# A change to a kernel

A Trainium2 kernel in Tile for eight cores. Each change is traced through the code before it is run; then its result is given, and at the end why.

## The reference

~~~python
import numpy as np
import jax
import jax.numpy as jnp
def _softmax(x, axis=-1):
    return jax.nn.softmax(x, axis=axis)
def _gelu(x):
    return jax.nn.gelu(x, approximate=True)
def _silu(x):
    return jax.nn.silu(x)
def _sigmoid(x):
    return jax.nn.sigmoid(x)
def _layernorm(x, axis=-1, eps=1e-05):
    m = jnp.mean(x, axis=axis, keepdims=True)
    v = jnp.var(x, axis=axis, keepdims=True)
    return (x - m) / jnp.sqrt(v + eps)
def _scatter_add(tgt, idx, src, axis=0):
    return tgt.at[idx].add(src)
def _segment_sum(src, seg, n):
    return jax.ops.segment_sum(src, seg, n)
kernel_name = 'mk_sandwich_d1_jaxref_r8_29403e'
def setup_float32(seed: int=0):
    np.random.seed(seed)
    _w = jnp.asarray
    def _L0_attn_setup():
        import jax, jax.numpy as jnp
        import numpy as np
        import math
        B, L, D, H = (32, 64, 512, 32)
        HD = D // H
        key = jax.random.key(0)
        ks = jax.random.split(key, 9)
        s = 1.0 / math.sqrt(D)
        return {'x': jax.random.normal(ks[0], (B, L, D), jnp.float32), 'Wq': jax.random.normal(ks[1], (D, D), jnp.float32) * s, 'bq': jax.random.normal(ks[2], (D,), jnp.float32) * s, 'Wk': jax.random.normal(ks[3], (D, D), jnp.float32) * s, 'bk': jax.random.normal(ks[4], (D,), jnp.float32) * s, 'Wv': jax.random.normal(ks[5], (D, D), jnp.float32) * s, 'bv': jax.random.normal(ks[6], (D,), jnp.float32) * s, 'Wo': jax.random.normal(ks[7], (D, D), jnp.float32) * s, 'bo': jax.random.normal(ks[8], (D,), jnp.float32) * s}
    _L0_attn_in = _L0_attn_setup()
    def _L0_ffn_setup():
        import jax, jax.numpy as jnp
        import numpy as np
        THRESH_FACTOR = 0.7
        def _bitlinear(x, w, scale):
            w_abs = jnp.abs(w)
            thr = jnp.mean(w_abs) * THRESH_FACTOR
            wq = jnp.sign(w) * (w_abs > thr).astype(w.dtype)
            w_scaled = wq * scale
            return jnp.einsum('bsd,od->bso', x, w_scaled)
        key = jax.random.key(0)
        k1, k2, k3, k4 = jax.random.split(key, 4)
        dim, hidden = (512, 2048)
        x = jax.random.normal(k1, (2, 256, dim), dtype=jnp.float32)
        gate_w = jax.random.normal(k2, (hidden, dim), dtype=jnp.float32) / np.sqrt(dim)
        up_w = jax.random.normal(k3, (hidden, dim), dtype=jnp.float32) / np.sqrt(dim)
        down_w = jax.random.normal(k4, (dim, hidden), dtype=jnp.float32) / np.sqrt(hidden)
        return {'x': x, 'gate_w': gate_w, 'gate_scale': jnp.ones((hidden, 1), jnp.float32), 'up_w': up_w, 'up_scale': jnp.ones((hidden, 1), jnp.float32), 'down_w': down_w, 'down_scale': jnp.ones((dim, 1), jnp.float32)}
    _L0_ffn_in = _L0_ffn_setup()
    _d = {'L0_attn_x': _L0_attn_in['x'], 'L0_attn_Wq': _L0_attn_in['Wq'], 'L0_attn_bq': _L0_attn_in['bq'], 'L0_attn_Wk': _L0_attn_in['Wk'], 'L0_attn_bk': _L0_attn_in['bk'], 'L0_attn_Wv': _L0_attn_in['Wv'], 'L0_attn_bv': _L0_attn_in['bv'], 'L0_attn_Wo': _L0_attn_in['Wo'], 'L0_attn_bo': _L0_attn_in['bo'], 'L0_ffn_gate_w': _L0_ffn_in['gate_w'], 'L0_ffn_gate_scale': _L0_ffn_in['gate_scale'], 'L0_ffn_up_w': _L0_ffn_in['up_w'], 'L0_ffn_up_scale': _L0_ffn_in['up_scale'], 'L0_ffn_down_w': _L0_ffn_in['down_w'], 'L0_ffn_down_scale': _L0_ffn_in['down_scale']}
    _x0 = _d['L0_attn_x']
    _d['L0_attn_x'] = jax.random.normal(jax.random.fold_in(jax.random.key(0), 1), (2, 512, 512), dtype=_x0.dtype)
    del _x0
    return _d
def reference_float32(L0_attn_x, L0_attn_Wq, L0_attn_bq, L0_attn_Wk, L0_attn_bk, L0_attn_Wv, L0_attn_bv, L0_attn_Wo, L0_attn_bo, L0_ffn_gate_w, L0_ffn_gate_scale, L0_ffn_up_w, L0_ffn_up_scale, L0_ffn_down_w, L0_ffn_down_scale):
    def _L0_attn_ref(x, Wq, bq, Wk, bk, Wv, bv, Wo, bo):
        import jax, jax.numpy as jnp
        import numpy as np
        import math
        B, L, D, H = (32, 64, 512, 32)
        HD = D // H
        b, l, d = x.shape
        h, hd = (H, HD)
        q = (x @ Wq.T + bq).reshape(b, l, h, hd).transpose(0, 2, 1, 3)
        k = (x @ Wk.T + bk).reshape(b, l, h, hd).transpose(0, 2, 1, 3)
        v = (x @ Wv.T + bv).reshape(b, l, h, hd).transpose(0, 2, 1, 3)
        scores = jnp.einsum('bhqd,bhkd->bhqk', q, k) / math.sqrt(hd)
        causal = jnp.tril(jnp.ones((l, l), bool))
        scores = jnp.where(causal, scores, -jnp.inf)
        att = jax.nn.softmax(scores, axis=-1)
        out = jnp.einsum('bhqk,bhkd->bhqd', att, v)
        out = out.transpose(0, 2, 1, 3).reshape(b, l, d)
        return out @ Wo.T + bo
    def _L0_ffn_ref(x, gate_w, gate_scale, up_w, up_scale, down_w, down_scale):
        import jax, jax.numpy as jnp
        import numpy as np
        THRESH_FACTOR = 0.7
        def _bitlinear(x, w, scale):
            w_abs = jnp.abs(w)
            thr = jnp.mean(w_abs) * THRESH_FACTOR
            wq = jnp.sign(w) * (w_abs > thr).astype(w.dtype)
            w_scaled = wq * scale
            return jnp.einsum('bsd,od->bso', x, w_scaled)
        gate = _bitlinear(x, gate_w, gate_scale)
        up = _bitlinear(x, up_w, up_scale)
        hidden = jax.nn.silu(gate) * up
        out = _bitlinear(hidden, down_w, down_scale)
        return out
    x = L0_attn_x
    x = x + _layernorm(_L0_attn_ref(_layernorm(x, axis=-1), L0_attn_Wq, L0_attn_bq, L0_attn_Wk, L0_attn_bk, L0_attn_Wv, L0_attn_bv, L0_attn_Wo, L0_attn_bo), axis=-1)
    x = x + _layernorm(_L0_ffn_ref(_layernorm(x, axis=-1), L0_ffn_gate_w, L0_ffn_gate_scale, L0_ffn_up_w, L0_ffn_up_scale, L0_ffn_down_w, L0_ffn_down_scale), axis=-1)
    return x
_drawn_inputs = setup_float32
def setup_float32(seed=0):
    import zlib
    import numpy as np
    out = dict(_drawn_inputs(seed))
    spreads = {'L0_ffn_gate_scale': (1.0, 0.2),
     'L0_ffn_up_scale': (1.0, 0.2),
     'L0_ffn_down_scale': (1.0, 0.2)}
    factors = {}
    for name, (base, spread) in spreads.items():
        noise = np.random.default_rng([zlib.crc32(name.encode()), seed]).standard_normal(out[name].shape)
        drawn = base * np.exp(spread * noise) if base else spread * noise
        out[name] = jnp.asarray(drawn.astype(out[name].dtype))
    for name, factor in factors.items():
        out[name] = (out[name] * factor).astype(out[name].dtype)
    return out
def setup_inputs():
    return {k: jnp.asarray(v).astype(jnp.bfloat16) for k, v in setup_float32(0).items()}
def reference(**inputs):
    out = reference_float32(**{k: v.astype(jnp.float32) for k, v in inputs.items()})
    return jax.tree.map(lambda v: v.astype(jnp.bfloat16), out)
~~~

## The kernel

This version passes the check below. Parts that the changes do not touch are left out, as marked.

~~~python
import concourse.bass as bass
from concourse import mybir
from concourse.replica_groups import CoreAddress, get_dma_mask_from_physical, logical_to_physical_core_id
BF = mybir.dt.bfloat16
F32 = mybir.dt.float32
I32 = mybir.dt.int32
ET = mybir.EngineType
ALU = mybir.AluOpType
ACTF = mybir.ActivationFunctionType
AX = mybir.AxisListType
RG = [list(range(8))]
ALL = ("core_a", "core_b", "hbm")
HG = ("core_b", "hbm")
BIG = -1.0e30
SAFE = 75.0
def input_shard_spec():
    return {
        "L0_attn_x": (None, ALL, None),
        "L0_attn_Wq": (HG, None), "L0_attn_bq": (HG,),
        "L0_attn_Wk": (HG, None), "L0_attn_bk": (HG,),
        "L0_attn_Wv": (HG, None), "L0_attn_bv": (HG,),
        "L0_attn_Wo": (ALL, None),
        "L0_ffn_gate_w": (ALL, None),
        "L0_ffn_up_w": (ALL, None), "L0_ffn_up_scale": (ALL, None),
        "L0_ffn_down_w": (None, ALL),
    }
def kernel(tc, ins, outs):
    nc = tc.nc
    out = outs[0]
    V, A, T, G, S = nc.vector, nc.scalar, nc.tensor, nc.gpsimd, nc.sync
    with (
# ... lines 32 to 34 left out
        tc.psum_pool(name="ps_s", bufs=2) as ps_s,
        tc.psum_pool(name="ps_o", bufs=1) as ps_o,
        tc.psum_pool(name="ps_m", bufs=2) as ps_m,
    ):
        man = tc.manual_schedule(engines={ET.Pool, ET.SP, ET.PE, ET.Activation, ET.DVE})
        man.__enter__()
        x = sb.tile([128, 512], BF, name="x")
        S.dma_start(out=x[:], in_=ins["L0_attn_x"].rearrange("b t d -> (b t) d"))
        A.preload_act_table_set("natural_log_exp_and_others")
        wqkv = sb.tile([128, 3, 512], BF, name="wqkv")
        for i, n in enumerate(("Wk", "Wq", "Wv")):
            S.dma_start(out=wqkv[:, i, :], in_=ins["L0_attn_" + n][:, :])
        gw = sb.tile([128, 2, 512], BF, name="gw")
        S.dma_start(out=gw[:], in_=ins["L0_ffn_gate_w"].rearrange("(t p) d -> p t d", p=128))
        uw = sb.tile([128, 2, 512], BF, name="uw")
        S.dma_start(out=uw[:], in_=ins["L0_ffn_up_w"].rearrange("(t p) d -> p t d", p=128))
        dw = sb.tile([128, 4, 256], BF, name="dw")
        S.dma_start(out=dw[:], in_=ins["L0_ffn_down_w"].rearrange("(t p) d -> p t d", p=128))
        vecs = cp.tile([128, 1], BF, name="vecs")
        with nc.allow_non_contiguous_dma("small vector"):
            S.dma_start(out=vecs[:, 0:1], in_=ins["L0_attn_bq"].rearrange("(p o) -> p o", o=1))
        bvr = cp.tile([1, 4, 128], BF, name="bvr")
        S.dma_start(out=bvr[:], in_=ins["L0_attn_bv"].rearrange("(o r d) -> o r d", o=1, r=1).broadcast_to([1, 4, 128]))
        wo = sb.tile([64, 512], BF, name="wo")
        S.dma_start(out=wo[:], in_=ins["L0_attn_Wo"][:, :])
        gsr = cp.tile([16, 128], BF, name="gsr")
        S.dma_start(out=gsr[:], in_=ins["L0_ffn_gate_scale"].rearrange("(r p) o -> r (p o)", p=128))
        usb = cp.tile([128, 2], BF, name="usb")
        with nc.allow_non_contiguous_dma("small vector"):
            S.dma_start(out=usb[:], in_=ins["L0_ffn_up_scale"].rearrange("(t p) o -> p (t o)", p=128))
        scd = cp.tile([128, 512], BF, name="scd")
        S.dma_start(out=scd[:], in_=ins["L0_ffn_down_scale"].rearrange("h o -> (o h)").partition_broadcast(128))
        bor = cp.tile([1, 512], BF, name="bor")
        S.dma_start(out=bor[:], in_=ins["L0_attn_bo"].rearrange("(o d) -> o d", o=1))
        xh = []
        for h in range(2):
            t = sb.tile([128, 256], BF, name="xh%d" % h)
# ... lines 72 to 75 left out
        idn = cp.tile([128, 128], BF, name="idn")
        G.memset(idn[:], 1.0)
        G.affine_select(out=idn[:], in_=idn[:], compare_op=ALU.is_equal, fill=0.0, base=0,
                        pattern=[[-1, 128]], channel_multiplier=1)
        maskq = cp.tile([128, 128], BF, name="maskq")
# ... lines 81 to 83 left out
        maskk = cp.tile([128, 128], BF, name="maskk")
# ... lines 85 to 87 left out
        fold = cp.tile([128, 128], F32, name="fold")
        epst = cp.tile([128, 1], F32, name="epst")
        V.memset(epst[:], 1e-5)
        zero = cp.tile([128, 1], F32, name="zero")
        V.memset(zero[:], 0.0)
        onef = cp.tile([64, 128], F32, name="onef")
        G.memset(onef[:], 1.0)
        nhalf = cp.tile([128, 1], F32, name="nhalf")
        V.memset(nhalf[:], -0.5)
        onesf = cp.tile([128, 128], F32, name="onesf")
        V.memset(onesf[:], 1.0 / (2048 * 512))
        ones = cp.tile([128, 128], BF, name="ones")
        V.memset(ones[:], 1.0)
        sl = sb.tile([128, 2, 2, 256], BF, name="sl")
        V.memset(sl[:], 0.0)
        dpat = cp.tile([128, 2, 32], BF, name="dpat")
        V.memset(dpat[:], 0.0)
        for a in range(2):
            V.memset(dpat[:, a, 16 * a:16 * a + 16], 1.0)
        vz = sb.tile([128, 4, 4, 2, 32], BF, name="vz")
        V.memset(vz[:], 0.0)
        xg = sb.tile([128, 4, 8, 64], BF, name="xg")
        ms_all = sb.tile([128, 8, 3], F32, name="ms_all")
        og = [sb.tile([128, 8, 32], BF, name="og%d" % h) for h in range(2)]
        wgu = [[sb.tile([128, 8, 4, 128], BF, name="wgu%d%d" % (t, g)) for g in range(2)] for t in range(2)]
        wdn = [sb.tile([128, 8, 512], BF, name="wdn%d" % t) for t in range(2)]
        wot = sb.tile([128, 8, 4, 64], BF, name="wot")
        fin = [sb.tile([128, 8, 256], BF, name="fin%d" % h) for h in range(2)]
# ... lines 116 to 120 left out
        def gather(dst, src):
            n = dst
            nd = len(src.shape) - 1
            ax = " ".join("abc"[:nd])
            s = sem.pop()
            if nd > 1:
                dst = dst.rearrange("p r %s -> p r (%s)" % (ax, ax))
                src = src.rearrange("p %s -> p (%s)" % (ax, ax))
            cc.remote_dma_broadcast_einops(dst, src, remote_sem=s, repeat="R p f -> S p R f")
            cc.wait_inc(s, 16, acquire=[n])
        dm = cp.tile([128, 2, 8, 64], BF, name="dm")
# ... lines 132 to 137 left out
        def residual_moments():
            for h in range(2):
                m = sb.tile([128, 1], F32, name="mvx%d" % h)
                for b in range(2):
                    for d in range(2):
                        r = 64 * d + 32 * b
                        G.tensor_copy(out=m[r:r + 32, :], in_=mv1[64 * b + 32 * h:64 * b + 32 * h + 32, 0:1])
                mvx.append(m)
        def residual(h):
            c = sb.tile([128, 256], F32, name="xc%d" % h)
            G.tensor_scalar(out=c[:], in0=xh[h][:], scalar1=mvx[h][:], scalar2=None, op0=ALU.subtract)
            xc.append(c)
        def stats(src, nm):
            st = wk.tile([src.shape[0], 6], F32, name=nm + "st")
            V.bn_stats(out=st[:], in_=src)
            mv = sb.tile([src.shape[0], 2], F32, name=nm + "mv")
            V.bn_aggr(out=mv[:], in_=st[:])
            return mv
        mv = stats(x[:], "l1")
        pm = cp.tile([128, 2], F32, name="pm")
        V.reduce_sum(out=pm[:], in_=idn[:].rearrange("p (j a d) -> p a j d", j=4, a=2), axis=AX.XY)
        pmq = cp.tile([128, 2], F32, name="pmq")
        V.tensor_scalar(out=pmq[:], in0=pm[:], scalar1=0.25, scalar2=None, op0=ALU.mult)
        hself = cp.tile([128, 8], F32, name="hself")
        V.reduce_sum(out=hself[:], in_=idn[:].rearrange("p (h d) -> p h d", h=8), axis=AX.X)
        hsel = cp.tile([128, 8], BF, name="hsel")
        V.tensor_copy(out=hsel[:], in_=hself[:])
        for d in range(2):
            G.tensor_tensor(out=fold[:, 64 * d:64 * d + 64], in0=idn[:, 0:64], in1=idn[:, 64:128], op=ALU.add)
        lnv = wk.tile([128, 1], F32, name="lnv")
        A.activation(out=lnv[:], in_=mv[:, 1:2], func=ACTF.Ln, bias=epst[:])
        rs1 = wk.tile([128, 1], F32, name="rs1")
        A.activation(out=rs1[:], in_=lnv[:], func=ACTF.Exp, scale=-0.5)
        xn = sb.tile([128, 512], BF, name="xn")
        V.tensor_scalar(out=xn[:], in0=x[:], scalar1=mv[:, 0:1], scalar2=rs1[:], op0=ALU.subtract, op1=ALU.mult)
        wT = sb.tile([128, 3, 4, 128], BF, name="wT")
        def w_transpose(i, cpy):
            tq = ps_m.tile([128, 4, 128], BF, name="tq", tag="m")
            for k in range(4):
                T.transpose(tq[:, k, :], wqkv[:, i, 128 * k:128 * k + 128], idn[:])
            cpy(out=wT[:, i, :, :], in_=tq[:])
        def warm(n, w=512):
            wm = ps_m.tile([128, 512], F32, name="wm", tag="m")
            for _ in range(n):
                T.matmul(wm[:, 0:w], lhsT=idn[:], rhs=wT[:, 0].rearrange("p k c -> p (k c)")[:, 0:w],
                         start=True, stop=True)
        w_transpose(0, A.copy)
        xnt = sb.tile([128, 8, 4, 64], BF, name="xnt")
        tps = [ps_s.tile([128, 3 if i == 0 else 1, 128], BF, name="tp%d" % i, tag="s") for i in range(2)]
        for k in range(4):
            T.transpose(tps[k // 3][:, k % 3, :], xn[:, 128 * k:128 * k + 128], idn[:])
        for b in range(2):
            for i, (cpy, k0, k1) in enumerate(((V.tensor_copy, 0, 3), (A.copy, 3, 4))):
# ... lines 191 to 197 left out
        msum = sb.tile([128, 3], F32, name="msum")
        for i, w in enumerate((gw, uw)):
            junk = wk.tile([128, 1024], BF, name="junk")
            A.activation(out=junk[:], in_=w[:].rearrange("p a b -> p (a b)"), func=ACTF.Abs,
                         accum_out=msum[:, i:i + 1])
        V.tensor_reduce(out=msum[:, 2:3], in_=dw[:].rearrange("p a b -> p (a b)"), axis=AX.X, op=ALU.add,
                        apply_absolute_value=True)
        gather(ms_all[:], msum[:])
        w_transpose(1, A.copy)
        w_transpose(2, V.tensor_copy)
        raw = [sb.tile([128, 2, 4, 128], BF, name="raw%d" % t) for t in range(3)]
        def raw_gu(t, cpy):
            tr = ps_s.tile([128, 2, 4, 128], BF, name="tr", tag="s")
            for g, w in enumerate((gw, uw)):
                for k in range(4):
                    T.transpose(tr[:, g, k, :], w[:, t, 128 * k:128 * k + 128], idn[:])
            cpy(out=raw[t][:], in_=tr[:])
        raw_gu(0, V.tensor_copy)
        raw_gu(1, V.tensor_copy)
        wot_s = sb.tile([128, 4, 64], BF, name="wot_s")
        tw = ps_m.tile([128, 4, 64], BF, name="tw", tag="m")
        for k in range(4):
            T.transpose(tw[:, k, :], wo[:, 128 * k:128 * k + 128], idn[0:64, 0:64])
        A.copy(out=wot_s[:], in_=tw[:])
        trd = ps_o.tile([128, 2, 4, 128], BF, name="trd", tag="po1")
        for t in range(2):
            for d in range(4):
                T.transpose(trd[:, t, d, :], dw[:, d, 128 * t:128 * t + 128], idn[:])
        A.copy(out=raw[2][:], in_=trd[:])
        gather(wot[:], wot_s[:])
        residual(0)
        bqf = cp.tile([128, 1], F32, name="bqf")
        V.tensor_copy(out=bqf[:], in_=vecs[:])
        bqm = cp.tile([128, 1], F32, name="bqm")
        V.tensor_tensor(out=bqm[:], in0=bqf[:], in1=pmq[:, 1:2], op=ALU.mult)
        usf = cp.tile([128, 2], F32, name="usf")
        V.tensor_copy(out=usf[:], in_=usb[:])
        pms = ps_s.tile([128, 24], F32, name="pms", tag="s")
        T.matmul(pms[:], lhsT=onesf[:], rhs=ms_all[:].rearrange("p r c -> p (r c)"), start=True, stop=True)
        tg = ps_m.tile([128, 16], BF, name="tg", tag="m")
        T.transpose(tg[:], gsr[:], idn[0:16, 0:16])
        gsc = cp.tile([128, 16], F32, name="gsc")
        A.copy(out=gsc[:], in_=tg[:])
        mean = sb.tile([128, 3], F32, name="mean")
        V.reduce_sum(out=mean[:], in_=pms[:].rearrange("p (r c) -> p c r", r=8), axis=AX.X)
        thr = sb.tile([128, 2, 3], F32, name="thr")
# ... lines 244 to 246 left out
        def ternary_ops(t, i):
            dst = sb.tile([128, 512], BF, name="tern%d%d" % (t, i))
            src = (raw[t][:, i] if i < 2 else raw[2][:, t]).rearrange("p k c -> p (k c)")
            gt = sb.tile([128, 512], BF, name="gt%d%d" % (t, i))
            lt = sb.tile([128, 512], BF, name="lt%d%d" % (t, i))
# ... lines 252 to 265 left out
        qz = sb.tile([128, 2, 512], BF, name="qz")
        kT = sb.tile([128, 512], BF, name="kT")
        sq = sb.tile([128, 2, 512], BF, name="sq")
        sk = sb.tile([128, 512], BF, name="sk")
        pk = [ps_o.tile([128, 256], F32, name="pk%d" % i, tag="po%d" % i) for i in range(2)]
        pq = [ps_m.tile([128, 256], F32, name="pq%d" % i, tag="m") for i in range(2)]
        def k_proj(i):
            for k in range(4):
                T.matmul(pk[i][:], lhsT=wT[:, 0, k, :], rhs=xg[:, k, 4 * i:4 * i + 4, :].rearrange("p r t -> p (r t)"),
                         start=(k == 0), stop=(k == 3))
        def q_proj(i):
            for k in range(4):
                T.matmul(pq[i][:], lhsT=wT[:, 1, k, :],
                         rhs=xg[:, k, :, 32 * i:32 * i + 32], start=(k == 0), stop=(k == 3))
        def q_evac(i, a):
            V.tensor_scalar(out=qz[:, a, 256 * i:256 * i + 256], in0=pq[i][:], scalar1=bqf[:],
                            scalar2=pmq[:, a:a + 1], op0=ALU.add, op1=ALU.mult)
        q_proj(0)
        k_proj(0)
        k_proj(1)
        q_evac(0, 0)
        A.copy(out=kT[:, 0:256], in_=pk[0][:])
        A.activation(out=qz[:, 1, 0:256], in_=pq[0][:], func=ACTF.Identity, scale=pmq[:, 1:2], bias=bqm[:])
        ops00[1]()
        ops00[2]()
        gather(wgu[0][0][:].rearrange("p r k c -> p r (k c)"), w_c00[:])
        V.tensor_copy(out=kT[:, 256:512], in_=pk[1][:])
        G.tensor_tensor(out=sk[:], in0=kT[:], in1=kT[:], op=ALU.mult)
        def segs(u):
            if u < 2:
                return [(u, 0, 0), (u, 1, 256)]
            return [(a, kb, 256 * a + 128 * (kb - 2)) for a in range(2) for kb in (2, 3)]
        po = [None, None]
        units = [(h, jp, u) for h in range(2) for jp in range(2) for u in range(3)]
        sps, pts = {}, {}
        def s_unit(i):
            h, jp, u = units[i]
            ps = ps_s.tile([128, 2, 512], F32, name="ps", tag="s")
            for (a, kb, o) in segs(u):
                n = 256 - 64 * kb
                for jj in range(2):
                    g = slice(32 * (2 * jp + jj), 32 * (2 * jp + jj) + 32)
                    T.matmul(ps[:, jj, o:o + n], lhsT=kT[g, 128 * kb:128 * kb + 128],
                             rhs=qz[g, a, 256 * h + 64 * kb:256 * h + 256], start=True, stop=True,
                             tile_position=(g.start, 0))
            sps[i] = ps
        def e_unit(i):
            h, jp, u = units[i]
            ps = sps.pop(i)
            pt = wk.tile([128, 2, 512], BF, name="pt", bufs=8)
            if u < 2:
                A.activation(out=pt[:, :, 0:448], in_=ps[:, :, 0:448], func=ACTF.Exp)
            else:
                A.activation(out=pt[:].rearrange("p j (g c) -> p j g c", c=256)[:, :, :, 0:192],
                             in_=ps[:].rearrange("p j (g c) -> p j g c", c=256)[:, :, :, 0:192], func=ACTF.Exp)
            pts[i] = pt
        def d_unit(i):
            h, jp, u = units[i]
            pt = pts[i]
            if u < 2:
                blk = pt[:].rearrange("p j (g c) -> p (j g) c", c=256)[:, :, 0:64]
            else:
                blk = pt[:].rearrange("p j (g c) -> p (j g) c", c=128)[:, :, 0:64]
            (G if u < 2 else V).tensor_tensor(out=blk, in0=blk, in1=dm[:, h, 0:blk.shape[1], :], op=ALU.mult)
        def pv_unit(i):
            h, jp, u = units[i]
            pt = pts.pop(i)
            if jp == 0 and u == 0:
                po[h] = ps_o.tile([128, 2, 256], F32, name="po%d" % h)
                if h == 1:
                    T.matmul(po[h][:].rearrange("p a q -> p (a q)"), lhsT=idn[:],
                             rhs=sl[:, h].rearrange("p a q -> p (a q)"), start=True, stop=False,
                             skip_group_check=True)
            for (a, kb, o) in segs(u):
                n = 256 - 64 * kb
                for jj in range(2):
                    last = (u == 2 and a == 1 and kb == 3)
                    first = (i == 0 and kb == 0)
                    c0 = 64 * jp + 32 * jj
                    c1 = 64 * (1 - jp) + 32 * jj
                    T.matmul(po[h][c0:c0 + 32, 0, 64 * kb:256], lhsT=vz[:, kb, 2 * jp + jj, a, :],
                             rhs=pt[:, jj, o:o + n], start=first, stop=last, tile_position=(0, c0),
                             skip_group_check=True)
                    T.matmul(po[h][c1:c1 + 32, 1, 64 * kb:256], lhsT=dpat[:, a, :],
                             rhs=pt[:, jj, o:o + n], start=first, stop=last, tile_position=(0, c1),
                             skip_group_check=True)
            if i == 0:
                for jj in range(2):
                    for r, z in ((64 + 32 * jj, 0), (32 * jj, 1)):
                        T.matmul(po[0][r:r + 32, z, :], lhsT=sl[:, 0, 0, 0:32], rhs=sl[:, 0, 1, :], start=True,
                                 stop=False, tile_position=(0, r), skip_group_check=True)
        recs, ots = [None, None], [None, None]
        def recips(h):
            lnd = wk.tile([128, 256], F32, name="lnd")
            A.activation(out=lnd[:], in_=po[h][:, 1, :], func=ACTF.Ln)
            recs[h] = wk.tile([128, 256], F32, name="rec")
            A.activation(out=recs[h][:], in_=lnd[:], func=ACTF.Exp, scale=-1.0)
            ots[h] = sb.tile([128, 256], BF, name="ot%d" % h)
        def quotients(h, i):
            r0, r1 = 64 * i, 64 * (1 - i)
            V.tensor_tensor(out=ots[h][r0:r0 + 64, :], in0=po[h][r0:r0 + 64, 0, :], in1=recs[h][r1:r1 + 64, :],
                            op=ALU.mult)
        def send(h):
            s = sem.pop()
            cc.remote_dma_broadcast_einops(og[h][:], ots[h][:].rearrange("p (s t) -> p s t", s=8), remote_sem=s,
                                           rearrange="R p S f -> S p R f")
            cc.wait_inc(s, 16, acquire=[og[h][:]])
        def proj_mm(h, ks, pp=None):
            if pp is None:
                pp = ps_o.tile([128, 512], F32, name="pp%d" % h, tag="po%d" % h)
            for k in ks:
                for d in range(2):
                    for b in range(2):
                        r = 64 * d + 32 * b
                        if k < 0:
                            lhsT, rhs = ones[0:1, 0:32], bor[:, 256 * d:256 * d + 256]
                        else:
                            lhsT, rhs = og[h][:, 4 * b + k, :], wot[:, 4 * d:4 * d + 4, k, :]
                        T.matmul(pp[r:r + 32, 0:256], lhsT=lhsT, rhs=rhs, start=(k < 0), stop=(k == 3),
                                 tile_position=(0, r), skip_group_check=True)
            return pp
        def rsqrt(out_, in_, act, scale=1.0):
            if act:
                l = wk.tile([128, 64], F32, name="lnr")[:, 0:in_.shape[1]]
                A.activation(out=l, in_=in_, func=ACTF.Ln, bias=epst[:], scale=scale)
                A.activation(out=out_, in_=l, func=ACTF.Exp, scale=-0.5)
                return
            v = wk.tile([128, 1], F32, name="veps")
            V.tensor_scalar(out=v[:], in0=in_, scalar1=scale, scalar2=1e-5, op0=ALU.mult, op1=ALU.add)
            G.tensor_tensor(out=out_, in0=v[:], in1=nhalf[:], op=ALU.pow)
        def moments(pp, nm):
            st = sb.tile([128, 2, 6], F32, name=nm + "st")
            V.bn_stats(out=st[:, 0, :], in_=pp[:, 0:256])
            for i in range(2):
                V.tensor_copy(out=st[64 * i:64 * i + 64, 1, :], in_=st[64 - 64 * i:128 - 64 * i, 0, :])
            mm = sb.tile([128, 2], F32, name=nm + "mm")
            V.bn_aggr(out=mm[:], in_=st[:])
            return mm
        class Norm:
            def __init__(self, h, act):
                self.h, self.act = h, act
            def moments(self):
                self.mm = moments(pp[self.h], "l2%d" % self.h)
            def scale2(self):
                self.rs2 = sb.tile([128, 1], F32, name="rs2%d" % self.h)
                rsqrt(self.rs2[:], self.mm[:, 1:2], self.act)
            def centre(self):
                h = self.h
                self.pc = sb.tile([128, 256], F32, name="pc%d" % h)
                V.tensor_scalar(out=self.pc[:], in0=pp[h][:, 0:256], scalar1=self.mm[:, 0:1], scalar2=None,
                                op0=ALU.subtract)
            def x1(self, out_, res):
                V.scalar_tensor_tensor(out=out_, in0=self.pc[:], scalar=self.rs2[:], in1=res, op0=ALU.mult,
                                       op1=ALU.add)
            def raw(self):
                h = self.h
                self.xr = sb.tile([128, 256], BF, name="xr%d" % h)
                self.x1(self.xr[:], xc[h][:])
            def square(self):
                h = self.h
                self.ssq = sb.tile([128, 1], F32, name="ssq%d" % h)
                junk = wk.tile([128, 256], BF, name="sqj")
                A.activation(out=junk[:], in_=self.xr[:], func=ACTF.Square, accum_out=self.ssq[:])
            def row_act(self):
                h = self.h
                xsq = sb.tile([128, 4, 64], BF, name="xsq%d" % h)
                A.activation(out=xsq[:], in_=self.xT[:], func=ACTF.Square)
                sm = pp[h][:, 256:320]
                for k in range(4):
                    T.matmul(sm, lhsT=ones[:], rhs=xsq[:, k, :], start=(k == 0), stop=(k == 3), skip_group_check=True)
                self.bcs = sb.tile([128, 64], F32, name="bcs%d" % h)
                rsqrt(self.bcs[:], sm, True, 1.0 / 512)
            def scale3(self):
                h = self.h
                sm = pp[h][:, 320:321]
                T.matmul(sm, lhsT=fold[:], rhs=self.ssq[:], start=True, stop=True, skip_group_check=True)
                self.rs3 = sb.tile([128, 1], F32, name="rs3%d" % h)
                rsqrt(self.rs3[:], sm, self.act, 1.0 / 512)
            def transpose(self):
                h = self.h
                self.t2 = ps_m.tile([128, 2, 128], BF, name="t2", tag="m")
                for k in range(2):
                    T.transpose(self.t2[:, k, :], self.xr[:, 128 * k:128 * k + 128], idn[:])
            def spread(self):
                h = self.h
                self.xT = sb.tile([128, 4, 64], BF, name="xT%d" % h)
                V.tensor_copy(out=self.xT[:].rearrange("p (d k) t -> p d k t", d=2),
                              in_=self.t2[:].rearrange("p k (d t) -> p d k t", d=2))
            def diagonal(self):
                h = self.h
                self.dg = sb.tile([64, 64], F32, name="dg%d" % h)
                V.tensor_scalar(out=self.dg[:], in0=idn[0:64, 0:64], scalar1=self.rs3[0:64, :], scalar2=None,
                                op0=ALU.mult)
            def row(self):
                h = self.h
                bc = pp[h][:, 256:320]
                T.matmul(bc, lhsT=onef[:], rhs=self.dg[:], start=True, stop=True, skip_group_check=True)
                self.bcs = sb.tile([128, 64], F32, name="bcs%d" % h)
                V.tensor_copy(out=self.bcs[:], in_=bc)
            def scaled(self):
                h = self.h
                self.xTs = sb.tile([128, 4, 64], BF, name="xTs%d" % h)
                V.tensor_tensor(out=self.xTs[:], in0=self.xT[:],
                                in1=self.bcs[:].unsqueeze(1).broadcast_to([128, 4, 64]), op=ALU.mult)
            def wide(self):
                x1w = sb.tile([128, 256], F32, name="x1w%d" % self.h)
                self.x1(x1w[:], xh[self.h][:])
                return x1w
        hid = [sb.tile([128, 16, 64], BF, name="hid%d" % h) for h in range(2)]
        SLOT = ("ssmss", "msmss")
        SUB = ((0, 4), (4, 4), (8, 4), (12, 2), (14, 2))
        def up_mm(h, xT, u, between=lambda: None):
            m0, n = SUB[u]
            tag = SLOT[h][u]
            pg = (ps_m if tag == "m" else ps_s).tile([128, 2, 256], F32, name="pg", tag=tag)
# ... lines 481 to 484 left out
                        T.matmul(pg[:, g, 64 * i:64 * i + 64], lhsT=wgu[t][g][:, r, k, :],
                                 rhs=xT[:, k, :], start=(k == 0), stop=(k == 3))
                if g == 0:
                    between()
            return pg
        def up_raw(h, pg, bcs, u=0):
            m0 = SUB[u][0]
            bc = bcs[:].unsqueeze(1).broadcast_to([128, 4, 64])
            gu = [wk.tile([128, 4, 64], F32, name="gu%d" % g) for g in range(2)]
            for g in range(2):
                V.tensor_tensor(out=gu[g][:], in0=pg[:, g, :].rearrange("p (i t) -> p i t", i=4), in1=bc, op=ALU.mult)
            sg = wk.tile([128, 4, 64], F32, name="sgr")
            for i in range(4):
                m = 2 * ((m0 + i) % 8) + (m0 + i) // 8
                A.activation(out=sg[:, i, :], in_=gu[0][:, i, :], func=ACTF.Silu, scale=gsc[:, m:m + 1])
            G.tensor_tensor(out=hid[h][:, m0:m0 + 4, :], in0=gu[1][:], in1=sg[:], op=ALU.mult)
        def up_act(h, pg, u):
            m0, n = SUB[u]
            sg = wk.tile([128, 256], F32, name="sg")
            for i in range(n):
                m = 2 * ((m0 + i) % 8) + (m0 + i) // 8
                A.activation(out=sg[:, 64 * i:64 * i + 64], in_=pg[:, 0, 64 * i:64 * i + 64], func=ACTF.Silu,
                             scale=gsc[:, m:m + 1])
            V.tensor_tensor(out=hid[h][:, m0:m0 + n, :].rearrange("p a b -> p (a b)"),
                            in0=pg[:, 1, 0:64 * n], in1=sg[:, 0:64 * n], op=ALU.mult)
        def down_mm(h):
            pd = ps_m.tile([128, 512], F32, name="pd", tag="m")
            for m in range(16):
                for d in range(2):
                    T.matmul(pd[64 * d:64 * d + 64, 0:256], lhsT=hid[h][:, m, :],
                             rhs=wdn[m // 8][:, m % 8, 256 * d:256 * d + 256],
                             start=(m == 0), stop=(m == 15), tile_position=(0, 64 * d), skip_group_check=True)
            return pd
        def finish(h, pd, x1w, mm, rs):
            y = wk.tile([128, 256], F32, name="y")
            V.tensor_scalar(out=y[:], in0=pd[:, 0:256], scalar1=mm[:, 0:1], scalar2=None, op0=ALU.subtract)
            yo = sb.tile([128, 256], BF, name="yo%d" % h)
            V.scalar_tensor_tensor(out=yo[:], in0=y[:], scalar=rs[:], in1=x1w[:], op0=ALU.mult, op1=ALU.add)
            return yo
        def store(h, eng):
            for d in range(2):
                for b in range(2):
                    eng.dma_start(
                        out=out[b].rearrange("(r h t) (e f) -> e h t r f", h=2, t=32, e=2)[d, h],
                        in_=fin[h][64 * d + 32 * b:64 * d + 32 * b + 32, :, :])
        s_unit(0)
        e_unit(0)
        V.tensor_tensor(out=sq[:, :, 0:256], in0=qz[:, :, 0:256], in1=qz[:, :, 0:256], op=ALU.mult)
        q_proj(1)
        s_unit(1)
        e_unit(1)
        pv = ps_o.tile([128, 4, 128], F32, name="pv", tag="po0")
        T.matmul(pv[:].rearrange("p t c -> p (t c)"), lhsT=ones[0:1, :], rhs=bvr[:].rearrange("p r d -> p (r d)"),
                 start=True, stop=False, skip_group_check=True)
        def v_proj(t):
            for k in range(4):
                T.matmul(pv[:, t, :], lhsT=xg[:, k, 2 * t:2 * t + 2, :].rearrange("p r t -> p (r t)"),
                         rhs=wT[:, 2, k, :], start=False, stop=(k == 3), skip_group_check=True)
        def v_evac(a):
            V.tensor_copy(out=vz[:, :, :, a, 16 * a:16 * a + 16],
                          in_=pv[:].rearrange("p t (j a d) -> p t j a d", j=4, a=2)[:, :, :, a, :])
        pn = ps_o.tile([128, 2, 4, 8], F32, name="pn", tag="po1")
        def q_norms(ts):
            for t in ts:
                for a in range(2):
                    T.matmul(pn[:, 0, t, :], lhsT=sq[:, a, 128 * t:128 * t + 128], rhs=hsel[:], start=(a == 0),
                             stop=(a == 1))
        todo = []
        dst = {}
        for (t, i) in ((0, 1), (1, 0), (1, 1), (0, 2), (1, 2)):
            w, ops = ternary_ops(t, i)
            out_ = (wgu[t][i][:].rearrange("p r k c -> p r (k c)") if i < 2 else wdn[t][:])
            dst[(t, i)] = (out_, w[:])
            todo += ops
        def dve(n):
            for _ in range(min(n, len(todo))):
                todo.pop(0)()
        d_unit(0)
        for a in range(2):
            q_evac(1, a)
        V.tensor_tensor(out=sq[:, :, 256:512], in0=qz[:, :, 256:512], in1=qz[:, :, 256:512], op=ALU.mult)
        v_proj(0)
        s_unit(2)
        e_unit(2)
        d_unit(1)
        v_proj(1)
        s_unit(3)
        e_unit(3)
        dve(2)
        q_norms((0, 1))
        for t in range(4):
            T.matmul(pn[:, 1, t, :], lhsT=sk[:, 128 * t:128 * t + 128], rhs=hsel[:], start=True, stop=True)
        q_norms((2, 3))
        nmx = sb.tile([128, 2], BF, name="nmx")
        V.tensor_reduce(out=nmx[:], in_=pn[:].rearrange("p i t h -> p i (t h)"), axis=AX.X, op=ALU.max)
        v_proj(2)
        s_unit(4)
        e_unit(4)
        dve(1)
        gather(*dst[(0, 1)])
        d_unit(3)
        pb = ps_m.tile([1, 2, 128], BF, name="pb", tag="m")
        for i in range(2):
            T.transpose(pb[:, i, :], nmx[:, i:i + 1], idn[:])
        v_proj(3)
        bmx = sb.tile([1, 2], F32, name="bmx")
        V.tensor_reduce(out=bmx[:], in_=pb[:], axis=AX.X, op=ALU.max)
        flag = sb.tile([1, 1], I32, name="flag")
        V.tensor_scalar(out=flag[:], in0=bmx[:, 0:1], scalar1=bmx[:, 1:2], scalar2=0.0,
                        op0=ALU.mult, op1=ALU.is_gt)
        s_unit(5)
        e_unit(5)
        v_evac(0)
        v_evac(1)
        dve(2)
        s_unit(6)
        ss = sps[6]
        e_unit(6)
        d_unit(4)
        pv_unit(0)
        fv = nc.values_load(flag[0:1, 0:1], engines=[ET.PE, ET.Activation, ET.DVE], min_val=0, max_val=1,
                            skip_runtime_bounds_check_because="flag is 0 or 1 by construction")
        slow_sem = tc.alloc_semaphore("slow")
        with tc.If(fv > 0):
            slow_attention(nc, tc, slow_sem, sb, ps_o, ps_m, po[0], ss, list(pts.values()), idn, qz, kT, vz, dpat, sl,
                           maskq, maskk)
        pp = [None, None]
        d_unit(2)
        s_unit(7)
        e_unit(7)
        pv_unit(1)
        pv_unit(2)
        dve(1)
        gather(*dst[(1, 0)])
        d_unit(5)
        s_unit(8)
        e_unit(8)
        d_unit(6)
        d_unit(7)
        pv_unit(3)
        pv_unit(4)
        pv_unit(5)
        s_unit(9)
        dve(1)
        recips(0)
        e_unit(9)
        d_unit(8)
        quotients(0, 0)
        quotients(0, 1)
        send(0)
        pv_unit(6)
        pv_unit(7)
        s_unit(10)
        e_unit(10)
        dve(2)
        gather(*dst[(1, 1)])
        pv_unit(8)
        warm(1)
        s_unit(11)
        e_unit(11)
        d_unit(9)
        d_unit(10)
# ... lines 647 to 653 left out
        pv_unit(10)
        n0, n1 = Norm(0, True), Norm(1, False)
        n0.moments()
        pv_unit(11)
# ... lines 658 to 704 left out
        def moments4(h, pd):
            mm = moments(pd, "l4%d" % h)
            rs = sb.tile([128, 1], F32, name="rs4%d" % h)
            rsqrt(rs[:], mm[:, 1:2], True)
            return mm, rs
        pd0 = down_mm(0)
# ... lines 711 to 729 left out
def slow_attention(nc, tc, sem, sb, ps_o, ps_m, po0, ss, pts, idn, qz, kT, vz, dpat, sl, maskq, maskk):
    V, A, T = nc.vector, nc.scalar, nc.tensor
    qn = sb.tile([128, 2, 512], BF, name="qn")
    kn = sb.tile([128, 2, 512], BF, name="kn")
    vd = sb.tile([128, 4, 4, 2, 64], BF, name="vd")
    e = sb.tile([128, 2], F32, name="e")
    ne = sb.tile([128, 2], F32, name="ne")
    mpad = sb.tile([128, 128], BF, name="mpad")
    spt = sb.tile([128, 2, 2, 512], BF, name="spt")
    rec = sb.tile([128, 512], F32, name="srec")
    tm = ps_m.tile([128, 128], BF, name="tm", tag="m")
    pb = [ps_o.tile([128, 512], F32, name="pslow", tag="po1")] * 2
    count = [0]
    def step(eng, *fs):
        if count[0]:
            eng.wait_ge(sem, count[0])
        for f in fs:
            last = f()
        last.then_inc(sem, 1)
        count[0] += 1
    done = {}
    with tc.tile_critical(name="slow", done=done):
# ... lines 752 to 755 left out
        for a in range(2):
            step(V, lambda: V.reduce_sum(out=e[:, a:a + 1], axis=AX.X,
                                         in_=idn[:].rearrange("p (j c) -> p c j", j=4)[:, 16 - 16 * a, :]))
        step(V, lambda: V.tensor_scalar(out=ne[:], in0=e[:], scalar1=-1.0, scalar2=1.0, op0=ALU.mult, op1=ALU.add))
        for a in range(2):
            step(V, lambda: V.tensor_scalar(out=kn[:, a, :], in0=kT[:], scalar1=ne[:, a:a + 1], scalar2=e[:, a:a + 1],
                                            op0=ALU.mult, op1=ALU.add))
            step(V, lambda: V.tensor_copy(out=vd[:, :, :, a, 0:32], in_=vz[:, :, :, a, :]))
            for kb in range(4):
                step(V, lambda: V.tensor_copy(out=vd[:, kb, :, a, 32:64],
                                              in_=dpat[:, a:a + 1, :].broadcast_to([128, 4, 32])))
        step(V, lambda: V.memset(mpad[:], 0.0))
        for qt in range(4):
            w = 128 * (qt + 1)
            for jp in range(2):
                for jj in range(2):
                    step(T, *[lambda a=a: T.matmul(
                        ss[:, a, 0:w], lhsT=qn[64 * jp + 32 * jj:64 * jp + 32 * jj + 32, a, 128 * qt:128 * qt + 128],
                        rhs=kT[64 * jp + 32 * jj:64 * jp + 32 * jj + 32, 0:w], start=True, stop=True,
                        tile_position=(64 * jp + 32 * jj, 0)) for a in range(2)])
                    for a in range(2):
                        step(V, lambda: V.tensor_tensor(out=ss[:, a, w - 128:w], in0=ss[:, a, w - 128:w],
                                                        in1=maskq[:], op=ALU.add))
                        c = 32 * (2 * jp + jj) + 16 * (1 - a)
                        step(V, lambda: V.tensor_reduce(out=mpad[:, c:c + 1], in_=ss[:, a, 0:w], axis=AX.X,
                                                        op=ALU.max, negate=True))
            step(T, lambda: T.transpose(tm[:], mpad[:], idn[:]))
            for a in range(2):
                step(V, lambda: V.scalar_tensor_tensor(
                    out=qn[:, a, 128 * qt:128 * qt + 128], in0=tm[:], scalar=e[:, a:a + 1],
                    in1=qn[:, a, 128 * qt:128 * qt + 128], op0=ALU.mult, op1=ALU.add))
        for jp in range(2):
            for kb in range(4):
                n = 512 - 128 * kb
                q = slice(128 * kb, 512)
                for a in range(2):
                    step(T, *[lambda jj=jj: T.matmul(
                        ss[:, jj, 0:n], lhsT=kn[64 * jp + 32 * jj:64 * jp + 32 * jj + 32, a, 128 * kb:128 * kb + 128],
                        rhs=qn[64 * jp + 32 * jj:64 * jp + 32 * jj + 32, a, q], start=True, stop=True,
                        tile_position=(64 * jp + 32 * jj, 0)) for jj in range(2)])
                    for jj in range(2):
                        step(V, lambda: V.tensor_tensor(out=ss[:, jj, 0:128], in0=ss[:, jj, 0:128],
                                                        in1=maskk[:], op=ALU.add))
                    step(A, lambda: A.activation(out=spt[:, a, :, 0:n], in_=ss[:, :, 0:n], func=ACTF.Exp))
                step(T, *[lambda a=a, jj=jj: T.matmul(
                    pb[jp][64 * jj:64 * jj + 64, q], lhsT=vd[:, kb, 2 * jp + jj, a, :], rhs=spt[:, a, jj, 0:n],
                    start=(kb == 0 and a == 0), stop=(kb == 3 and a == 1), tile_position=(0, 64 * jj),
                    skip_group_check=True) for a in range(2) for jj in range(2)])
            for jj in range(2):
                step(V, lambda: V.reciprocal(out=rec[64 * jj + 32:64 * jj + 64, :],
                                             in_=pb[jp][64 * jj + 32:64 * jj + 64, :]))
                for h in range(2):
                    step(V, lambda: V.tensor_tensor(
                        out=sl[64 * jp + 32 * jj:64 * jp + 32 * jj + 32, h, 0, :].rearrange("p (r t) -> p r t", r=8),
                        in0=pb[jp][64 * jj:64 * jj + 32, :].rearrange("p (r h t) -> p r h t", r=8, h=2)[:, :, h, :],
                        in1=rec[64 * jj + 32:64 * jj + 64, :].rearrange("p (r h t) -> p r h t", r=8, h=2)[:, :, h, :],
                        op=ALU.mult))
        for t in (ss, *pts):
            step(V, lambda: V.memset(t[:], 0.0))
        step(V, lambda: V.memset(sl[:, :, 1, :], 1.0))
        step(T, lambda: T.matmul(po0[:].rearrange("p a q -> p (a q)"), lhsT=idn[:],
                                 rhs=sl[:, 0].rearrange("p a q -> p (a q)"), start=True, stop=False,
                                 skip_group_check=True))
        step(V, lambda: V.memset(qz[:], 0.0))
        step(V, lambda: V.memset(vz[:], 0.0))
        step(V, lambda: V.memset(dpat[:], 0.0))
        done[(sem, count[0])] = [t[:] for t in [qn, kn, vd, e, ne, mpad, spt, rec, tm, qz, vz, dpat, sl, kT, idn,
                                                maskq, maskk, po0, ss, *pts, pb[0]]]
~~~

## The check

Each version is built for the chip and then run in the instruction-level simulator with its race detector on. The run must end, and the outputs must be finite and agree with the reference within bounds. A version can fail by a data race, a semaphore race, a deadlock, NaN or inf, wrong values, a read of memory that it has not written, or a refusal by the build. The simulator fills memory that was never written with NaN and refuses most reads of bytes that still belong to an earlier tile. Tile gives a tile its slot at its first write; tiles of one tag take their slots in the order in which the code first writes them, while other ready work may be reordered; a deadlock over slots is found when the kernel is built.

## Change 1, to the kernel above

~~~diff
--- before.py
+++ after.py
@@ -327,33 +327,27 @@
             else:
                 blk = pt[:].rearrange("p j (g c) -> p (j g) c", c=128)[:, :, 0:64]
             (G if u < 2 else V).tensor_tensor(out=blk, in0=blk, in1=dm[:, h, 0:blk.shape[1], :], op=ALU.mult)
+        def po_init(h):
+            po[h] = ps_o.tile([128, 2, 256], F32, name="po%d" % h)
+            T.matmul(po[h][:].rearrange("p a q -> p (a q)"), lhsT=idn[:],
+                     rhs=sl[:, h].rearrange("p a q -> p (a q)"), start=True, stop=False, skip_group_check=True)
         def pv_unit(i):
             h, jp, u = units[i]
             pt = pts.pop(i)
-            if jp == 0 and u == 0:
-                po[h] = ps_o.tile([128, 2, 256], F32, name="po%d" % h)
-                if h == 1:
-                    T.matmul(po[h][:].rearrange("p a q -> p (a q)"), lhsT=idn[:],
-                             rhs=sl[:, h].rearrange("p a q -> p (a q)"), start=True, stop=False,
-                             skip_group_check=True)
+            if i == 6:
+                po_init(1)
             for (a, kb, o) in segs(u):
                 n = 256 - 64 * kb
                 for jj in range(2):
                     last = (u == 2 and a == 1 and kb == 3)
-                    first = (i == 0 and kb == 0)
                     c0 = 64 * jp + 32 * jj
                     c1 = 64 * (1 - jp) + 32 * jj
                     T.matmul(po[h][c0:c0 + 32, 0, 64 * kb:256], lhsT=vz[:, kb, 2 * jp + jj, a, :],
-                             rhs=pt[:, jj, o:o + n], start=first, stop=last, tile_position=(0, c0),
+                             rhs=pt[:, jj, o:o + n], start=False, stop=last, tile_position=(0, c0),
                              skip_group_check=True)
                     T.matmul(po[h][c1:c1 + 32, 1, 64 * kb:256], lhsT=dpat[:, a, :],
-                             rhs=pt[:, jj, o:o + n], start=first, stop=last, tile_position=(0, c1),
+                             rhs=pt[:, jj, o:o + n], start=False, stop=last, tile_position=(0, c1),
                              skip_group_check=True)
-            if i == 0:
-                for jj in range(2):
-                    for r, z in ((64 + 32 * jj, 0), (32 * jj, 1)):
-                        T.matmul(po[0][r:r + 32, z, :], lhsT=sl[:, 0, 0, 0:32], rhs=sl[:, 0, 1, :], start=True,
-                                 stop=False, tile_position=(0, r), skip_group_check=True)
         recs, ots = [None, None], [None, None]
         def recips(h):
             lnd = wk.tile([128, 256], F32, name="lnd")
@@ -533,7 +527,7 @@
         q_proj(1)
         s_unit(1)
         e_unit(1)
-        pv = ps_o.tile([128, 4, 128], F32, name="pv", tag="po0")
+        pv = ps_o.tile([128, 4, 128], F32, name="pv", tag="po1")
         T.matmul(pv[:].rearrange("p t c -> p (t c)"), lhsT=ones[0:1, :], rhs=bvr[:].rearrange("p r d -> p (r d)"),
                  start=True, stop=False, skip_group_check=True)
         def v_proj(t):
@@ -543,7 +537,7 @@
         def v_evac(a):
             V.tensor_copy(out=vz[:, :, :, a, 16 * a:16 * a + 16],
                           in_=pv[:].rearrange("p t (j a d) -> p t j a d", j=4, a=2)[:, :, :, a, :])
-        pn = ps_o.tile([128, 2, 4, 8], F32, name="pn", tag="po1")
+        pn = ps_m.tile([128, 2, 4, 8], F32, name="pn", tag="m")
         def q_norms(ts):
             for t in ts:
                 for a in range(2):
@@ -590,8 +584,9 @@
         bmx = sb.tile([1, 2], F32, name="bmx")
         V.tensor_reduce(out=bmx[:], in_=pb[:], axis=AX.X, op=ALU.max)
         flag = sb.tile([1, 1], I32, name="flag")
-        V.tensor_scalar(out=flag[:], in0=bmx[:, 0:1], scalar1=bmx[:, 1:2], scalar2=0.0,
+        V.tensor_scalar(out=flag[:], in0=bmx[:, 0:1], scalar1=bmx[:, 1:2], scalar2=0.98 * SAFE * SAFE,
                         op0=ALU.mult, op1=ALU.is_gt)
+        po_init(0)
         s_unit(5)
         e_unit(5)
         v_evac(0)
~~~

### Trace

1. Hunks in order.
 - `po_init(h)` is new: it allocates `po[h]` in `ps_o` and issues one full-bank matmul, `lhsT=idn`, `rhs=sl[:, h]`, `start=True`.
 - `pv_unit`: `po[1]` is initialised at `i == 6`; all accumulating matmuls take `start=False`; `first` and the four trailing zero matmuls of unit 0 go.
 - `pv` moves from tag `po0` to `po1`.
 - `pn` moves from `ps_o`/`po1` to `ps_m`/`m`.
 - The flag threshold goes from 0.0 to `0.98 * SAFE * SAFE`, and `po_init(0)` is issued before `s_unit(5)`.

2. Banks. `ps` is 2·512·4 = 4 KiB, two banks, times two slots: four banks. `po0` and `po1` take one each, and `ps_m` takes two. The sum is eight, as before. `pn` is 2·4·8·4 = 256 B, so `m` keeps its one-bank slots. `po[h]` is 2·256·4 = 2 KiB, one bank, so the matmul of 512 fp32 columns is legal. Both operands are bf16 in SBUF.

3. Tag `po0`. Does `po[0]` wait on a reader issued after it? The order is `pk[0]`, `po[0]`, later `pp0`. The reader of `pk[0]` is `A.copy(out=kT[:, 0:256], in_=pk[0][:])`, far earlier. With `pv` still in `po0`, `po_init(0)` would precede `v_evac(0)` and `v_evac(1)` and wait on them; the move of `pv` takes that wait away.

4. Tag `po1`. The order is `trd`, `pk[1]`, `pv`, `pslow`, `po[1]`, later `pp1`. `trd` is drained by `A.copy(out=raw[2][:], in_=trd[:])`. `pk[1]` is drained by `V.tensor_copy(out=kT[:, 256:512], in_=pk[1][:])`, which stands before the first write of `pv`. `pv` is last read by `v_evac(1)`, before the `tc.If`, so `pslow` has its slot. `po[1]` comes at unit 6, after that branch. No wait points forward.

5. Tag `m`, two slots. Around the change the order is `pq[0]`, `pq[1]`, `pn`, `pb`, then `tm` or `wm`. `pn` needs the slot of `pq[0]`, read by `q_evac(0, 0)` and by the activation into `qz[:, 1, 0:256]`, both before `s_unit(0)`. `pb` needs the slot of `pq[1]`, whose readers `q_evac(1, a)` stand just after `d_unit(0)`. `tm` needs `pn` gone; its reader is the `nmx` reduction, issued before `pb`. Each slot is freed by earlier code.

6. Flags inside `pv` and `pn`. `pv` gets one `start=True` matmul over 4·128 = 512 columns, then `start=False` adds. Does a `q_norms` start clear its bits? `pn` lies in another bank. Inside `pn`, each (0, t) pair runs start then stop back to back, so a later start clears bits of finished columns only. The Trainium skill's PSUM page says such a start clears bits over the bank and quadrants, and leaves data.

7. Bits of `po[0]`. `po_init(0)` writes all 128 partitions and 512 columns with zeros, since `V.memset(sl[:], 0.0)` ran and nothing writes `sl` before the branch. It sets every bit. In `pv_unit(0)`, a=0, kb=0 writes columns 0:256 of rows c0 = 0, 32 in plane 0 and c1 = 64, 96 in plane 1; kb=1 writes 64:256. All add to zero. Unit 3 has jp=1: c0 = 64, 96 and c1 = 0, 32, which the same initial matmul covered. That replaces the removed zeroing of exactly those rows. TensorE matmuls complete in program order, so the initial write lands first. Unit 5 ends with `stop`.

8. Bits of `po[1]`. At i=6, units[6] is (1, 0, 0), the same moment as the old `jp == 0 and u == 0` for h=1. Could `pv_unit(0)` now meet `po[0] = None`? No: `po_init(0)` is called earlier in the body. `sps`, `pts` and the argument `po[0]` of `slow_attention` are bound too.

9. Which branch runs now? `sq` sums the squares of q/4 over 16 channels and `sk` those of k. With layernormed x and weights of scale 1/sqrt(512), each channel of q or k has variance near 1, so a squared norm is about 16 and at most perhaps 50 to 60. The product is about (60/16)·60 = 225 at the extreme, against 0.98·5625 = 5512.5. The flag becomes 0; previously any positive product took the slow branch. The fast results now reach the output for the first time.

10. Fast values. Score magnitudes are bounded by sqrt(225) = 15, so exp stays near 3e6 at most, finite in bf16 and fp32. `vz[..., a, 16a:16a+16]` puts two heads on 32 rows; `dpat[:, a, 16a:16a+16]` puts their sums on matching rows c1. `quotients` pairs rows 64i of plane 0 with rows 64(1-i) of `recs`, which is the c0/c1 pairing. Denominators are positive if the diagonal survives the mask.

11. Causal coverage. For kb the queries start at column 64·kb, which is rank 2·kb, and key block kb holds ranks 2kb and 2kb+1. Only the first 64 columns need a mask, and `d_unit` multiplies those. For u<2 the blocks lie at 0 and 256 in each j: four blocks. For u=2 they lie at 0, 128, 256, 384: eight. `dm` has eight per h. Its construction is left out and is not guessed at. Every exp is masked before use: `d_unit(0)` before `pv_unit(0)`, `d_unit(1)` and `d_unit(2)` before units 1 and 2, units 3 to 8 likewise. The `d_unit(11)` call is left out.

12. Unwritten columns. `e_unit` for u<2 writes 0:448, and pv reads 0:256 and 256:448. For u=2 it writes 0:192 and 256:448, and pv reads 0:128, 128:192 and the same shifted. All are written.

13. The branch not taken. Does anything need bytes or increments from it? `sl`, `vz`, `dpat` and `qz` have values before it. `slow_sem` is incremented only inside; the printed waits on it are those in `step`, also inside. What the builder emits from `done` for users such as Pool in `d_unit(5)` is not printed; the `If` is scheduled as a unit, and no printed line waits outside it. If a slow run did occur, its `start=True` matmul rewrites `po0` after unit 0, and the later units add zeros, as `vz` and `dpat` are cleared.

14. The slot moves and bit states all close. The riskiest new access is the `start=False` accumulation over all of `po[0]`, closed by `po_init(0)`'s full-bank `start=True` matmul, whose bank is free after the `kT` copy. The residual doubt is the fast path becoming live with `dm` unseen and the skipped branch's semaphore. The forecast is a pass.

Verdict before the run: it passes the check (chance of passing: 85 in 100).

### Result

The version passed the check.

## Why change 1 passed

A near version produced NaN or inf:

~~~text
concourse.bass_interp.WorkerFailure: Worker process crashed during simulation: 1 (exit code 1), 2 (exit code 1), 3 (exit code 1), 4 (exit code 1), 5 (exit code 1), 6 (exit code 1), 7 (exit code 1), 8 (exit code 1)
Worker 1 raised bass_rust.NonfiniteError: dt.float32@po0_500_set+256:[[512, 128], [1, 256]]_acted has 4096 nonfinite elements, 12.5%
(The other workers' errors are in this exception's `raised`, and on stderr.)
~~~

From that version to this one (the hunks that bear on the fault; 2 others are left out):

~~~diff
--- before.py
+++ after.py
@@ -328,31 +328,25 @@
                 blk = pt[:].rearrange("p j (g c) -> p (j g) c", c=128)[:, :, 0:64]
             (G if u < 2 else V).tensor_tensor(out=blk, in0=blk, in1=dm[:, h, 0:blk.shape[1], :], op=ALU.mult)
+        def po_init(h):
+            po[h] = ps_o.tile([128, 2, 256], F32, name="po%d" % h)
+            T.matmul(po[h][:].rearrange("p a q -> p (a q)"), lhsT=idn[:],
+                     rhs=sl[:, h].rearrange("p a q -> p (a q)"), start=True, stop=False, skip_group_check=True)
         def pv_unit(i):
             h, jp, u = units[i]
             pt = pts.pop(i)
-            if jp == 0 and u == 0:
-                po[h] = ps_o.tile([128, 2, 256], F32, name="po%d" % h)
-                if h == 1:
-                    T.matmul(po[h][:].rearrange("p a q -> p (a q)"), lhsT=idn[:],
-                             rhs=sl[:, h].rearrange("p a q -> p (a q)"), start=True, stop=False,
-                             skip_group_check=True)
+            if i == 6:
+                po_init(1)
             for (a, kb, o) in segs(u):
                 n = 256 - 64 * kb
                 for jj in range(2):
                     last = (u == 2 and a == 1 and kb == 3)
-                    first = (i == 0 and kb == 0)
                     c0 = 64 * jp + 32 * jj
                     c1 = 64 * (1 - jp) + 32 * jj
                     T.matmul(po[h][c0:c0 + 32, 0, 64 * kb:256], lhsT=vz[:, kb, 2 * jp + jj, a, :],
-                             rhs=pt[:, jj, o:o + n], start=first, stop=last, tile_position=(0, c0),
+                             rhs=pt[:, jj, o:o + n], start=False, stop=last, tile_position=(0, c0),
                              skip_group_check=True)
                     T.matmul(po[h][c1:c1 + 32, 1, 64 * kb:256], lhsT=dpat[:, a, :],
-                             rhs=pt[:, jj, o:o + n], start=first, stop=last, tile_position=(0, c1),
+                             rhs=pt[:, jj, o:o + n], start=False, stop=last, tile_position=(0, c1),
                              skip_group_check=True)
-            if i == 0:
-                for jj in range(2):
-                    for r, z in ((64 + 32 * jj, 0), (32 * jj, 1)):
-                        T.matmul(po[0][r:r + 32, z, :], lhsT=sl[:, 0, 0, 0:32], rhs=sl[:, 0, 1, :], start=True,
-                                 stop=False, tile_position=(0, r), skip_group_check=True)
         recs, ots = [None, None], [None, None]
         def recips(h):
@@ -593,4 +587,5 @@
         V.tensor_scalar(out=flag[:], in0=bmx[:, 0:1], scalar1=bmx[:, 1:2], scalar2=0.98 * SAFE * SAFE,
                         op0=ALU.mult, op1=ALU.is_gt)
+        po_init(0)
         s_unit(5)
         e_unit(5)
~~~

The break point is the state of the `has_written` bits in the `po[0]` bank. In the near version `pv_unit(0)` first accumulated a=0, kb=0 and 1. Only then did it zero the other plane with `start=True` at `(64 + 32 * jj, 0), (32 * jj, 1)`. The rule, from the Trainium skill's PSUM page, is that a start clears bits over the whole 2 KiB bank in each quadrant written, whichever columns it writes. The zeroing of plane 0 on rows 64 and up therefore cleared the bits of the live plane 1 sums there. Unit 1 (a=1) then overwrote columns 0:256, and `dpat[:, 1]` puts zero on the a=0 rows, 64-79 and 96-111. Unit 2 refills only columns 128:256. That leaves 32 rows × 128 columns = 4096 zeros, and `func=ACTF.Ln` turns them into -inf. The message gives 4096 elements, 12.5% of 128 × 256, on the `po0` view at +256. The numerators on rows 0-63 lost their terms in the same way.

Now `po_init(0)` issues the only start of `po[0]` on the fast path, over all rows and columns before any sum, and every later matmul has `start=False`.

The original kernel also held the faulty lines. Its 0.0 threshold selected the slow arm, whose full-bank `T.matmul(po0[:]...` with `start=True` discarded the damage.

The trace in hindsight. The forecast was right. Step 7 decided it: one initial matmul covers both planes, and the later units only add. It treated the removed zeroing as merely replaced and did not say that those starts wiped live sums. Step 6 had stated the clearing rule, but for `pn`.

Recounting the eight banks, 5512.5, 225 and the slot orders gives the same numbers. One detail is false. Step 13 names Pool as the user in `d_unit(5)`, but unit 5 is (0, 1, 2), and `G if u < 2 else V` puts it on the vector engine. The Pool user of a tile in `done` after the branch is `d_unit(6)`, and the forecast does not turn on it.

Step 9's norm bound was an estimate. Steps 11 and 13 left open the construction of `dm`, the call `d_unit(11)` and what the skipped arm emits from `done`. The pass settles these for the simulator with these inputs. A run on a chip is not run.

To carry over. When PSUM groups share a bank and quadrant, list every `start=True` in issue order and check that none follows a partial sum still being accumulated, even at disjoint columns. When a changed flag threshold selects another arm, recheck values that the old arm used to overwrite.
